# Expert feed-forward: the up-projection bias moves from a matmul on the tensor engine to an add on the vector engine

A Trainium2 kernel in raw Bass, reviewed for correctness before it was run.

## The reference

~~~python
import numpy as np
import jax
import jax.numpy as jnp
def _softmax(x, axis=-1):
    return jax.nn.softmax(x, axis=axis)
def _gelu(x):
    return jax.nn.gelu(x, approximate=True)
def _silu(x):
    return jax.nn.silu(x)
def _sigmoid(x):
    return jax.nn.sigmoid(x)
def _layernorm(x, axis=-1, eps=1e-05):
    m = jnp.mean(x, axis=axis, keepdims=True)
    v = jnp.var(x, axis=axis, keepdims=True)
    return (x - m) / jnp.sqrt(v + eps)
def _scatter_add(tgt, idx, src, axis=0):
    return tgt.at[idx].add(src)
def _segment_sum(src, seg, n):
    return jax.ops.segment_sum(src, seg, n)
kernel_name = 'mk_xattn_ffn_d1_seqx_r8_85533e'
def setup_inputs(seed: int=0):
    np.random.seed(seed)
    _w = jnp.asarray
    def _rec_inputs():
        import jax
        import jax.numpy as jnp
        _rk = jax.random.key(seed)
        x = -0.000125 + 0.9999 * jax.random.normal(jax.random.fold_in(_rk, 1), (8, 128, 128), jnp.float32)
        _lenS = 128 - jax.random.randint(jax.random.fold_in(_rk, 7), (8,), 0, max(1, 128 // 4) + 1, jnp.int32)
        _lenS2 = 128 - jax.random.randint(jax.random.fold_in(_rk, 8), (8,), 0, max(1, 128 // 4) + 1, jnp.int32)
        _ctx_1024P = jax.random.normal(jax.random.fold_in(_rk, 11), (8, 16, 128), jnp.float32)
        _ctx_1024c = jax.random.dirichlet(jax.random.fold_in(_rk, 511), 0.3 * jnp.ones((16,), jnp.float32), (8, 128))
        _ctx_1024t = jnp.einsum('bsk,bkd->bsd', _ctx_1024c, _ctx_1024P)
        _ctx_1024t = _ctx_1024t * jax.lax.rsqrt(jnp.mean(jnp.square(_ctx_1024t)) + 1e-12) * 0.953939
        ctx_1024 = -1.52775e-05 + 0.999936 * (_ctx_1024t + 0.3 * jax.random.normal(jax.random.fold_in(_rk, 611), (8, 128, 128), jnp.float32))
        return (x, ctx_1024)
    x, ctx_1024 = _rec_inputs()
    def _L0_xattn_setup():
        import jax, jax.numpy as jnp
        import numpy as np
        N_HEADS = 4
        IN_FEATURES = 128
        def _channel_attention(qm, km, vm, scale):
            b, n, c = qm.shape
            d = c // N_HEADS
            qh = qm.reshape(b, n, N_HEADS, d).transpose(0, 2, 3, 1)
            kh = km.reshape(b, n, N_HEADS, d).transpose(0, 2, 3, 1)
            vh = vm.reshape(b, n, N_HEADS, d).transpose(0, 2, 3, 1)
            scores = jnp.einsum('bhdn,bhen->bhde', qh, kh) * scale
            attn = jax.nn.softmax(scores, axis=-1)
            out = jnp.einsum('bhde,bhen->bhdn', attn, vh)
            return out.transpose(0, 3, 1, 2).reshape(b, n, c)
        key = jax.random.key(seed)
        ks = jax.random.split(key, 20)
        B, HW, C = (2, 2048, 128)
        inp = {'q': jax.random.normal(ks[0], (B, HW, C), dtype=jnp.float32), 'k': jax.random.normal(ks[1], (B, HW, C), dtype=jnp.float32), 'v': jax.random.normal(ks[2], (B, HW, C), dtype=jnp.float32)}
        names = ['wqg', 'bqg', 'wkg', 'bkg', 'wvg', 'bvg', 'wql', 'bql', 'wkl', 'bkl', 'wvl', 'bvl', 'wp', 'bp']
        for i, n in enumerate(names):
            inp[n] = jax.random.normal(ks[3 + i], (C,), dtype=jnp.float32)
        return inp
    _L0_xattn_all = _L0_xattn_setup()
    _L0_xattn_in = {k: v for k, v in _L0_xattn_all.items() if k in ('wqg', 'bqg', 'wkg', 'bkg', 'wvg', 'bvg', 'wql', 'bql', 'wkl', 'bkl', 'wvl', 'bvl', 'wp', 'bp')}
    del _L0_xattn_all
    def _L0_ffn_setup():
        import jax, jax.numpy as jnp
        import numpy as np
        B, S, D, F, E, K = (4, 256, 128, 512, 8, 2)
        key = jax.random.key(seed)
        ks = jax.random.split(key, 8)
        x = jax.random.normal(ks[0], (B, S, D), dtype=jnp.float32)
        router_w = jax.random.normal(ks[1], (E, D), dtype=jnp.float32) * 0.02
        w1_w = jax.random.normal(ks[2], (E, F, D), dtype=jnp.float32) * 0.02
        w1_b = jax.random.normal(ks[3], (E, F), dtype=jnp.float32) * 0.02
        w2_w = jax.random.normal(ks[4], (E, D, F), dtype=jnp.float32) * 0.02
        w2_b = jax.random.normal(ks[5], (E, D), dtype=jnp.float32) * 0.02
        wg_w = jax.random.normal(ks[6], (E, F, D), dtype=jnp.float32) * 0.02
        wg_b = jax.random.normal(ks[7], (E, F), dtype=jnp.float32) * 0.02
        return {'x': x, 'router_w': router_w, 'w1_w': w1_w, 'w1_b': w1_b, 'w2_w': w2_w, 'w2_b': w2_b, 'wg_w': wg_w, 'wg_b': wg_b}
    _L0_ffn_all = _L0_ffn_setup()
    _L0_ffn_in = {k: v for k, v in _L0_ffn_all.items() if k in ('router_w', 'w1_w', 'w1_b', 'w2_w', 'w2_b', 'wg_w', 'wg_b')}
    del _L0_ffn_all
    return {'x': x, 'ctx_1024': ctx_1024, 'L0_xattn_wqg': _L0_xattn_in['wqg'], 'L0_xattn_bqg': _L0_xattn_in['bqg'], 'L0_xattn_wkg': _L0_xattn_in['wkg'], 'L0_xattn_bkg': _L0_xattn_in['bkg'], 'L0_xattn_wvg': _L0_xattn_in['wvg'], 'L0_xattn_bvg': _L0_xattn_in['bvg'], 'L0_xattn_wql': _L0_xattn_in['wql'], 'L0_xattn_bql': _L0_xattn_in['bql'], 'L0_xattn_wkl': _L0_xattn_in['wkl'], 'L0_xattn_bkl': _L0_xattn_in['bkl'], 'L0_xattn_wvl': _L0_xattn_in['wvl'], 'L0_xattn_bvl': _L0_xattn_in['bvl'], 'L0_xattn_wp': _L0_xattn_in['wp'], 'L0_xattn_bp': _L0_xattn_in['bp'], 'L0_ffn_router_w': _L0_ffn_in['router_w'], 'L0_ffn_w1_w': _L0_ffn_in['w1_w'], 'L0_ffn_w1_b': _L0_ffn_in['w1_b'], 'L0_ffn_w2_w': _L0_ffn_in['w2_w'], 'L0_ffn_w2_b': _L0_ffn_in['w2_b'], 'L0_ffn_wg_w': _L0_ffn_in['wg_w'], 'L0_ffn_wg_b': _L0_ffn_in['wg_b']}
def reference(x, ctx_1024, L0_xattn_wqg, L0_xattn_bqg, L0_xattn_wkg, L0_xattn_bkg, L0_xattn_wvg, L0_xattn_bvg, L0_xattn_wql, L0_xattn_bql, L0_xattn_wkl, L0_xattn_bkl, L0_xattn_wvl, L0_xattn_bvl, L0_xattn_wp, L0_xattn_bp, L0_ffn_router_w, L0_ffn_w1_w, L0_ffn_w1_b, L0_ffn_w2_w, L0_ffn_w2_b, L0_ffn_wg_w, L0_ffn_wg_b):
    import jax
    import jax.numpy as jnp
    def _L0_xattn_ref(q, k, v, wqg, bqg, wkg, bkg, wvg, bvg, wql, bql, wkl, bkl, wvl, bvl, wp, bp):
        import jax, jax.numpy as jnp
        import numpy as np
        N_HEADS = 4
        IN_FEATURES = 128
        def _channel_attention(qm, km, vm, scale):
            b, n, c = qm.shape
            d = c // N_HEADS
            qh = qm.reshape(b, n, N_HEADS, d).transpose(0, 2, 3, 1)
            kh = km.reshape(b, n, N_HEADS, d).transpose(0, 2, 3, 1)
            vh = vm.reshape(b, n, N_HEADS, d).transpose(0, 2, 3, 1)
            scores = jnp.einsum('bhdn,bhen->bhde', qh, kh) * scale
            attn = jax.nn.softmax(scores, axis=-1)
            out = jnp.einsum('bhde,bhen->bhdn', attn, vh)
            return out.transpose(0, 3, 1, 2).reshape(b, n, c)
        scale = IN_FEATURES ** (-0.5)
        att_global = _channel_attention(q * wqg + bqg, k * wkg + bkg, v * wvg + bvg, scale)
        att_local = _channel_attention(q * wql + bql, k * wkl + bkl, v * wvl + bvl, scale)
        att = att_global + att_local
        return 2.0 * att * wp + bp
    def _L0_ffn_ref(x, router_w, w1_w, w1_b, w2_w, w2_b, wg_w, wg_b):
        import jax, jax.numpy as jnp
        import numpy as np
        B, S, D, F, E, K = (4, 256, 128, 512, 8, 2)
        probs = jax.nn.softmax(jnp.einsum('bsd,ed->bse', x, router_w), axis=-1)
        token_probs, probs_idx = jax.lax.top_k(probs, K)
        gates = jnp.sum(token_probs[..., None] * jax.nn.one_hot(probs_idx, E, dtype=x.dtype), axis=-2)
        gates_e = jnp.moveaxis(gates, -1, 0)
        def body(acc, params):
            w1w, w1b, w2w, w2b, wgw, wgb, g = params
            y = jax.nn.gelu(jnp.einsum('bsd,fd->bsf', x, wgw) + wgb, approximate=False)
            h = y * (jnp.einsum('bsd,fd->bsf', x, w1w) + w1b)
            out = jnp.einsum('bsf,df->bsd', h, w2w) + w2b
            return (acc + out * g[..., None], None)
        acc0 = jnp.zeros_like(x)
        out, _ = jax.lax.scan(body, acc0, (w1_w, w1_b, w2_w, w2_b, wg_w, wg_b, gates_e))
        return out
    x = x + _L0_xattn_ref(_layernorm(x, axis=-1), ctx_1024, ctx_1024, L0_xattn_wqg, L0_xattn_bqg, L0_xattn_wkg, L0_xattn_bkg, L0_xattn_wvg, L0_xattn_bvg, L0_xattn_wql, L0_xattn_bql, L0_xattn_wkl, L0_xattn_bkl, L0_xattn_wvl, L0_xattn_bvl, L0_xattn_wp, L0_xattn_bp)
    x = x + _L0_ffn_ref(_layernorm(x, axis=-1), L0_ffn_router_w, L0_ffn_w1_w, L0_ffn_w1_b, L0_ffn_w2_w, L0_ffn_w2_b, L0_ffn_wg_w, L0_ffn_wg_b)
    return x
_drawn_inputs = setup_inputs
def setup_inputs(seed=0):
    import zlib
    import numpy as np
    out = dict(_drawn_inputs(seed))
    spreads = {}
    factors = {'L0_ffn_router_w': 8.0,
     'L0_ffn_w1_w': 8.0,
     'L0_ffn_w1_b': 8.0,
     'L0_ffn_w2_w': 8.0,
     'L0_ffn_w2_b': 29.696,
     'L0_ffn_wg_w': 8.0,
     'L0_ffn_wg_b': 8.0}
    for name, (base, spread) in spreads.items():
        noise = np.random.default_rng([zlib.crc32(name.encode()), seed]).standard_normal(out[name].shape)
        drawn = base * np.exp(spread * noise) if base else spread * noise
        out[name] = jnp.asarray(drawn.astype(out[name].dtype))
    for name, factor in factors.items():
        out[name] = (out[name] * factor).astype(out[name].dtype)
    return out
~~~

## The kernel before

This version passed the check below.

Parts that the change does not touch are left out, as marked.

~~~python
from contextlib import ExitStack
import concourse.bass as bass
from concourse import mybir
F32 = mybir.dt.float32
F32R = mybir.dt.float32r
BF16 = mybir.dt.bfloat16
F16 = mybir.dt.float16
I32 = mybir.dt.int32
ALU = mybir.AluOpType
ACT = mybir.ActivationFunctionType
AX = mybir.AxisListType.X
P = 128
B = 8
D = 128
H = 4
HD = D // H
E = 8
F = 512
FC = F // P
K = 2
W3 = 2 * F + FC * D
BW = 2 * F + D
SMALL = 8 * HD + 5 + E + E * BW // P
PAIRS = K * B * P
T = (PAIRS + E * (P - 1)) // P
SCALE = float(D) ** -0.5
EPS = 1e-5
XG = 4
GN = 2
GB = B // GN
PARTS = 3
def program(nc, x, ctxn, ctxT, small_pack, bp_row, wpack, out):
    with ExitStack() as st:
        def sb(name, shape, dt=F32):
            return st.enter_context(nc.sbuf_tensor(name, shape, dt))
        def sem(name):
            return st.enter_context(nc.semaphore(name))
        def dram(name, shape, dt=F32):
            return nc.dram_tensor(name, shape, dt, kind="Internal").ap()
        tokens_dram = dram("tokens_dram", [P * B, D])
        results_dram = dram("results_dram", [PAIRS + T * P, D])
        parts_dram = dram("parts_dram", [PARTS, E * BW], BF16)
        ident = sb("ident", [P, P])
        ones = sb("ones", [P, P])
        ones_bf = sb("ones_bf", [P, P], BF16)
        before = sb("before", [P, P], BF16)
        lower = sb("lower", [P, E, E])
# ... lines 48 to 54 left out
        row_no = sb("row_no", [P, 1], I32)
        pick = sb("pick", [P, E, P], BF16)
        minus_half = sb("minus_half", [P, B])
        xs = sb("xs", [P, B, D])
        CW = D + 1
# ... lines 60 to 66 left out
        b_raw = small[:, 8 * HD + 5 + E:SMALL]
        bp = sb("bp", [1, D])
        xn = sb("xn", [P, B, D])
        x1 = sb("x1", [P, B, D])
# ... lines 71 to 113 left out
        past = sb("past", [P, E])
        cmp_t = sb("cmp_t", [P, T, E])
        expert = sb("expert", [P, T])
        expert_i = sb("expert_i", [P, T + 1], I32)
        in_tile = sb("in_tile", [P, K * B, T])
        tile_rhs = sb("tile_rhs", [P, K * B, 2, T], F16)
        lane_lhs = sb("lane_lhs", [P, K * B, P], F16)
        src = sb("src", [P, T])
        dst = sb("dst", [P, T])
        pad = sb("pad", [P, T])
        src_i = sb("src_i", [P, T], I32)
        dst_i = sb("dst_i", [P, T], I32)
        w_hi = sb("w_hi", [P, E, 2 * F], F32R)
        w_lo = sb("w_lo", [P, E, 2 * F], F32R)
        w_down = sb("w_down", [P, E, FC, 2, D], F32R)
        b_part = sb("b_part", [P, PARTS, E * BW // P], BF16)
        b_rest = sb("b_rest", [P, PARTS - 1, E * BW // P])
        b_rows = sb("b_rows", [P, BW], BF16)
        xg = sb("xg", [P, XG, D])
        xT_hi = sb("xT_hi", [D, 2, P], F32R)
        xT_lo = sb("xT_lo", [D, 2, P], F32R)
        act = sb("act", [P, 2, F])
        hid = sb("hid", [P, 2, F])
        hT_hi = sb("hT_hi", [P, 2, FC, P], F32R)
        hT_lo = sb("hT_lo", [P, 2, FC, P], F32R)
        y = sb("y", [P, 2, D])
        res = cc[:, 0:B * K * D].rearrange("p (b k d) -> p b k d", b=B, k=K)
        fin = xn
        ps = st.enter_context(nc.psum_tensor("ps", [P, 8, 512], F32))
        G = [ps[:, 2 * g:2 * g + 2, 0:2 * CW].rearrange("p k (b d) -> p k b d", d=CW) for g in range(GN)]
        CSUM = ps[:, 4:6, :].rearrange("p k (b d) -> p (k b) d", d=D)
        ATT = [ps[:, 6 + g, :].rearrange("p (b d) -> p b d", d=D) for g in range(GN)]
        XN2T = [ps[:, g, :].rearrange("p (b d) -> p b d", d=D) for g in range(GN)]
        LOGIT = [ps[:, 2 + g, 0:GB * E].rearrange("p (b e) -> p b e", e=E) for g in range(GN)]
        PLACE = ps[:, 4, 0:(B + 1) * E].rearrange("p (b e) -> p b e", e=E)
        INV = ps[:, 5, 0:2 * T].rearrange("p (c t) -> p c t", t=T)
        pG = [ps[:, 0, :], ps[:, 1, :]]
        pU = [ps[:, 2, :], ps[:, 3, :]]
        pH = [ps[:, 4, :].rearrange("p (c n) -> p c n", n=P), ps[:, 5, :].rearrange("p (c n) -> p c n", n=P)]
        pX = ps[:, 6, 0:P]
        pY = ps[:, 7, 0:2 * D]
        x_in = [sem("x_in0"), sem("x_in1")]
        c_in = sem("c_in"); cT_in = sem("cT_in"); small_in = sem("small_in")
        b_out = sem("b_out"); brow_in = sem("brow_in"); brow_zero = sem("brow_zero")
        bp_in = sem("bp_in")
        w_in = [sem(f"w_in{e}") for e in range(E)]
        w_hi_done = sem("w_hi_done"); w_lo_pool = sem("w_lo_pool"); w_lo_dve = sem("w_lo_dve")
        b_split = sem("b_split")
        pool_step = sem("pool_step"); dve_step = sem("dve_step")
        consts = sem("consts"); ones_bf_done = sem("ones_bf_done"); ident_done = sem("ident_done"); x1_stats = sem("x1_stats"); ones_col = sem("ones_col"); blk_zero = sem("blk_zero"); pick_done = sem("pick_done")
        factors = sem("factors"); csum_ps = sem("csum_ps"); csum_sb = sem("csum_sb")
        uq_done = sem("uq_done")
        var_done = sem("var_done"); rstd_done = sem("rstd_done"); nmr_done = sem("nmr_done")
        xn_dve = sem("xn_dve"); xn_act = sem("xn_act")
        g_ps = sem("g_ps"); g_act = sem("g_act"); xsum_sb = sem("xsum_sb"); t2_done = sem("t2_done")
        s_done = sem("s_done"); exp_done = sem("exp_done"); attn_done = sem("attn_done")
        r_done = sem("r_done"); mrT_done = sem("mrT_done"); blk_act = sem("blk_act"); blk_dve = sem("blk_dve")
        att_ps = sem("att_ps"); xn2_dve = sem("xn2_dve"); xn2_act = sem("xn2_act"); tokens_out = sem("tokens_out")
        x1_done = sem("x1_done")
        xn2T_ps = sem("xn2T_ps"); xn2T_sb = sem("xn2T_sb"); logit_ps = sem("logit_ps")
        logit_sb = sem("logit_sb"); pexp_done = sem("pexp_done")
        chosen_done = sem("chosen_done"); place_ps = sem("place_ps"); experts_done = sem("experts_done")
        lane_done = sem("lane_done"); in_tile_done = sem("in_tile_done"); tile_rhs_act = sem("tile_rhs_act"); tile_rhs_done = sem("tile_rhs_done")
        inv_ps = sem("inv_ps"); src_done = sem("src_done"); dst_done = sem("dst_done")
        gathered = [sem(f"gathered{i}") for i in range(XG)]
        scattered = [sem("scattered0"), sem("scattered1")]
        xT_ps = sem("xT_ps"); xT_hi_done = sem("xT_hi_done"); xT_lo_done = sem("xT_lo_done")
        gate_ps = sem("gate_ps"); up_ps = sem("up_ps"); act_done = sem("act_done"); hid_done = sem("hid_done")
        hT_ps = sem("hT_ps"); hT_hi_done = sem("hT_hi_done"); hT_lo_done = sem("hT_lo_done")
        y_ps = sem("y_ps"); y_done = sem("y_done")
        res_in = [sem(f"res_in{i}") for i in range(4)]
        fin_done = sem("fin_done"); out_done = sem("out_done")
        N_CONST = 9
        DVE_LOWS = (5, 6)
        def chunks(a):
            return a.rearrange("p (c d) -> p c d", d=D)
        def low_gate_up(eng, e):
            eng.wait_ge(w_hi_done, e + 1)
            return eng.tensor_tensor(w_lo[:, e, :], w_lo[:, e, :].bitcast(F32), w_hi[:, e, :].bitcast(F32), ALU.subtract)
        def low_down(eng, e):
            eng.wait_ge(w_hi_done, e + 1)
            return eng.tensor_tensor(w_down[:, e, :, 1, :], w_down[:, e, :, 1, :].bitcast(F32),
                                     w_down[:, e, :, 0, :].bitcast(F32), ALU.subtract)
        UNROLL = XG
        HEAD = 4
        TAIL = HEAD + (T - 1 - HEAD) // UNROLL * UNROLL
        def real(t):
            return not isinstance(t, int) or 0 <= t < T
        def again(t):
            return not isinstance(t, int) or t >= 2
        def pipeline(eng, turn):
            for s in range(-2, HEAD):
                turn(s, s % UNROLL, s % 2)
            with eng.Fori(HEAD, TAIL, UNROLL) as s:
                for i in range(UNROLL):
                    turn(s + i, i, i % 2)
            for s in range(TAIL, T + 2):
                turn(s, s % UNROLL, s % 2)
        block = st.enter_context(nc.Block())
        @block.sync
        def _(sp):
            sp.dma_start(xs[:, 0:GB, :], x[0:GB].rearrange("b n d -> n b d")).then_inc(x_in[0], 16)
            sp.dma_start(cn[:, :, 0:D], ctxn.rearrange("b n d -> n b d")).then_inc(c_in, 16)
            for e in range(E):
                sp.dma_start(w_lo[:, e, :].bitcast(F32), wpack[:, e, 0:2 * F]).then_inc(w_in[e], 16)
                sp.dma_start(w_down[:, e, :, 1, :].bitcast(F32), chunks(wpack[:, e, 2 * F:W3])).then_inc(w_in[e], 16)
                if e == 2:
                    sp.dma_start(cT, ctxT).then_inc(cT_in, 16)
            sp.wait_ge(b_split, 1)
            sp.dma_start(parts_dram.rearrange("j (p c) -> p j c", p=P), b_part[:]).then_inc(b_out, 16)
            sp.wait_ge(b_out, 16)
            sp.wait_ge(brow_zero, 1)
            sp.dma_start(b_rows[0:PARTS * E, :], parts_dram.rearrange("j (e c) -> (j e) c", e=E)).then_inc(brow_in, 16)
            tokens = tokens_dram.rearrange("(n b) d -> n b d", b=B)
            for g in range(GN):
                sp.wait_ge(xn2_dve, GB // 2 * (g + 1))
                sp.wait_ge(xn2_act, GB // 2 * (g + 1))
                gs = slice(g * GB, (g + 1) * GB)
                sp.dma_start(tokens[:, gs, :], xn2[:, gs, :]).then_inc(tokens_out, 16)
            sp.wait_ge(scattered[0], 16 * ((T + 1) // 2))
            sp.wait_ge(scattered[1], 16 * (T // 2))
            rows_of = results_dram[0:PAIRS, :].rearrange("(n b k) d -> n b k d", b=B, k=K)
            for i in range(0, 4, 2):
                sp.dma_start(res[:, 2 * i:2 * i + 2], rows_of[:, 2 * i:2 * i + 2]).then_inc(res_in[i], 16)
            for i in range(4):
                sp.wait_ge(fin_done, i + 1)
                sp.dma_start(out[2 * i:2 * i + 2].rearrange("b n d -> n b d"), fin[:, 2 * i:2 * i + 2, :]).then_inc(out_done, 16)
            sp.wait_ge(out_done, 64)
        @block.gpsimd
        def _(pool):
            done = [0]
            def step(ins):
                done[0] += 1
                ins.then_inc(pool_step, 1)
                pool.wait_ge(pool_step, done[0])
            def count(ap, pattern, base=0, per_row=0):
                pool.iota(ap, pattern, base=base, channel_multiplier=per_row,
                          allow_small_or_imprecise_dtypes=True).then_inc(consts, 1)
            pool.memset(ones_bf[:], 1.0).then_inc(ones_bf_done, 1)
            pool.memset(ones[:], 1.0).then_inc(ones_col, 1)
# ... lines 254 to 263 left out
            pool.iota(row_no[:], [[0, 1]], base=0, channel_multiplier=1).then_inc(ones_col, 1)
            count(tile_edge[:], [[P, T]])
            count(tile_no[:], [[1, T]])
            count(lane_no[:], [[1, P]])
            count(src_id[:], [[0, K], [1, B]], per_row=B)
            step(pool.memset(ident[:], 0.0))
            pool.affine_select(out=ident[:], in_=ident[:], compare_op=ALU.not_equal, fill=1.0, base=0,
                               pattern=[[-1, P]], channel_multiplier=1).then_inc(ident_done, 1)
            count(pad_row[:], [[P, T]], base=PAIRS + 1, per_row=1)
            count(rank_no[:], [[-1, E]], base=E)
            def low(e):
                low_gate_up(pool, e)
                low_down(pool, e).then_inc(w_lo_pool, 1)
            def inverse_root(n):
                g = n % GN
                pool.wait_ge(var_done, n + 1)
                gs = slice(g * GB, (g + 1) * GB)
                pool.tensor_tensor(rstd[:, gs], var[:, gs], minus_half[:, gs], ALU.pow).then_inc(rstd_done, 1)
            inverse_root(0)
            inverse_root(1)
            pool.wait_ge(factors, 1)
            pool.wait_ge(csum_sb, 4)
            for g in range(GN):
                cs = csum[:, g * GB:(g + 1) * GB].unsqueeze(1).to_broadcast([D, 2, GB, HD])
                pool.tensor_tensor(uq[:, g], cs, bqk[:].unsqueeze(2).to_broadcast([D, 2, GB, HD]),
                                   ALU.mult).then_inc(uq_done, 1)
            low(0)
            for g in range(GN):
                pool.wait_ge(attn_done, g + 1)
                pool.tensor_tensor(t2[:, g], s[:, g], row[:, 3].unsqueeze(2).to_broadcast([D, 2, GB, HD]),
                                   ALU.mult).then_inc(r_done, 1)
            low(1)
            low(2)
            inverse_root(2)
            inverse_root(3)
            low(3)
            low(4)
            low(7)
            pool.wait_ge(in_tile_done, 1)
            pool.tensor_tensor(tile_rhs[:, :, 0, :], in_tile[:],
                               src_id[:].rearrange("p k b -> p (k b)").unsqueeze(2).to_broadcast([P, K * B, T]),
                               ALU.mult).then_inc(tile_rhs_done, 1)
            def gather(t):
                if t >= XG:
                    pool.wait_ge(xT_ps, t + 1 - XG)
                pool.indirect_dma_start(xg[:, t % XG, :], None, tokens_dram,
                                        bass.IndirectOffsetOnAxis(ap=src_i[:, t:t + 1], axis=0)).then_inc(gathered[t % XG], 16)
            def scatter(t):
                pool.wait_ge(y_done, t + 1)
                pool.indirect_dma_start(results_dram, bass.IndirectOffsetOnAxis(ap=dst_i[:, t:t + 1], axis=0),
                                        y[:, t % 2, :], None).then_inc(scattered[t % 2], 16)
            pool.wait_ge(src_done, 1)
            pool.wait_ge(tokens_out, 32)
# ... lines 317 to 326 left out
        def _(sc):
            sc.dma_start(xs[:, GB:B, :], x[GB:B].rearrange("b n d -> n b d")).then_inc(x_in[1], 16)
            sc.dma_start(small[:], small_pack).then_inc(small_in, 16)
            sc.dma_start(bp[:], bp_row).then_inc(bp_in, 16)
            def high(e):
                sc.wait_ge(w_in[e], 32)
                sc.copy(w_hi[:, e, :], w_lo[:, e, :].bitcast(F32))
                sc.copy(w_down[:, e, :, 0, :], w_down[:, e, :, 1, :].bitcast(F32)).then_inc(w_hi_done, 1)
            def normed(src, dst, g, n, dst_done):
                sc.wait_ge(nmr_done, n + 1)
                for b in range(g * GB + 1, (g + 1) * GB, 2):
                    sc.activation(dst[:, b, :], src[:, b, :], ACT.Identity, bias=nmr[:, b:b + 1],
                                  scale=rstd[:, b:b + 1]).then_inc(dst_done, 1)
            for g in range(GN):
# ... lines 341 to 386 left out
            def turn(s, i, q):
                if real(s):
                    sc.wait_ge(gate_ps, s + 1)
                    if again(s):
                        sc.wait_ge(hid_done, s - 1)
                    sc.activation(act[:, q, :], pG[q], ACT.Gelu).then_inc(act_done, 1)
                if real(s - 1):
                    sc.wait_ge(hT_ps, s)
                    if again(s - 1):
                        sc.wait_ge(y_ps, s - 2)
                    sc.copy(hT_hi[:, 1 - q], pH[1 - q]).then_inc(hT_hi_done, 1)
                if real(s + 2):
                    sc.wait_ge(xT_ps, s + 3)
                    if again(s + 2):
                        sc.wait_ge(up_ps, s + 1)
                    sc.copy(xT_hi[:, q, :], pX).then_inc(xT_hi_done, 1)
            pipeline(sc, turn)
            sc.wait_ge(scattered[0], 16 * ((T + 1) // 2))
# ... lines 405 to 409 left out
        def _(v):
# ... lines 411 to 431 left out
            def variance(gs, n):
# ... lines 433 to 445 left out
                for g in gs:
                    after(last[g])
                    v.tensor_scalar(part(var, g), part(var, g), 1.0 / D, EPS, ALU.mult, ALU.add).then_inc(var_done, 1)
                    last[g] = mark(v.tensor_scalar(part(mean, g), part(mean, g), 0.5, None, ALU.mult))
            def normed(src, dst, g, n, dst_done):
                v.wait_ge(rstd_done, n + 1)
                after(last[g])
                v.scalar_tensor_tensor(out=part(nmr, g), in0=part(mean, g), scalar=-1.0, in1=part(rstd, g),
                                       op0=ALU.mult, op1=ALU.mult).then_inc(nmr_done, 1)
                for b in range(g * GB, (g + 1) * GB, 2):
                    v.tensor_scalar(dst[:, b, :], src[:, b, :], mean[:, b:b + 1], rstd[:, b:b + 1],
                                    ALU.subtract, ALU.mult).then_inc(dst_done, 1)
            def low(e):
                low_gate_up(v, e)
                low_down(v, e).then_inc(w_lo_dve, 1)
            v.memset(b_rows[:].bitcast(I32), 0).then_inc(brow_zero, 1)
            v.memset(blk[:].rearrange("p g m b d -> p (g m b d)"), 0.0).then_inc(blk_zero, 1)
            v.memset(chosen[:, B, :], 0.0)
# ... lines 464 to 473 left out
            factor(bqk, 0, 2, 1.0)
            v.tensor_scalar(bq_sum[:], col[:, 2:4], float(P), None, ALU.mult).then_inc(factors, 1)
            factor(wqk, 0, 0, 1.0)
            for g in range(GN):
# ... lines 478 to 502 left out
            for g in range(GN):
                v.tensor_tensor(t2[:, g], qsum[:, :, g * GB:(g + 1) * GB].unsqueeze(3).to_broadcast([D, 2, GB, HD]),
                                by_head(row[:, 1]), ALU.mult).then_inc(t2_done, 1)
            def ctx_part(g):
                v.wait_ge(uq_done, g + 1)
# ... lines 508 to 525 left out
            for g in range(GN):
                after(last[g])
                v.tensor_tensor(flat(s, g), flat(s, g), over(rsum, g), ALU.mult).then_inc(attn_done, 1)
            for g in range(GN):
                v.wait_ge(attn_done, g + 1)
# ... lines 531 to 574 left out
            def wide(a, g):
                return part(a, g).unsqueeze(2).to_broadcast([P, GB, E])
            for g in range(GN):
                v.wait_ge(logit_sb, g + 1)
                last[g] = mark(v.scalar_tensor_tensor(out=part(key, g), in0=part(logit, g), scalar=0.0, in1=ranks,
                                                      op0=ALU.is_equal, op1=ALU.mult))
            both(lambda g: v.tensor_reduce(part(kmax, g), part(key, g), AX, ALU.max))
            both(lambda g: v.tensor_tensor(part(mask[:, 0], g), part(key, g), wide(kmax, g), ALU.is_equal))
            both(lambda g: v.scalar_tensor_tensor(out=part(second, g), in0=part(mask[:, 0], g), scalar=-3.0e38,
                                                  in1=part(logit, g), op0=ALU.mult, op1=ALU.add))
            both(lambda g: v.tensor_reduce(part(lmax, g), part(second, g), AX, ALU.max))
            both(lambda g: v.tensor_tensor(part(key, g), part(second, g), wide(lmax, g), ALU.is_equal))
            both(lambda g: v.tensor_tensor(part(key, g), part(key, g), ranks, ALU.mult))
            both(lambda g: v.tensor_reduce(part(kmax, g), part(key, g), AX, ALU.max))
            both(lambda g: v.tensor_tensor(part(mask[:, 1], g), part(key, g), wide(kmax, g), ALU.is_equal))
            for g in range(GN):
                after(last[g])
                v.tensor_tensor(part(chosen, g), part(mask[:, 0], g), part(mask[:, 1], g), ALU.add).then_inc(chosen_done, 1)
            for g in range(GN):
                v.wait_ge(pexp_done, g + 1)
                last[g] = mark(v.tensor_reduce(part(psum_e, g), part(prob, g), AX, ALU.add))
            v.wait_ge(place_ps, 1)
            step(v.tensor_tensor(cmp[:], PLACE[:, B, :].unsqueeze(2).to_broadcast([P, E, B]),
                                 tile_edge[:, 0:B].unsqueeze(1).to_broadcast([P, E, B]), ALU.is_gt))
            step(v.tensor_reduce(ntile[:], cmp[:], AX, ALU.add))
            step(v.tensor_tensor(cmp[:], lower_p[:], ntile[:].unsqueeze(1).to_broadcast([P, E, E]), ALU.mult))
            step(v.tensor_reduce(first[:], cmp[:], AX, ALU.add))
            step(v.tensor_tensor(place[:], PLACE[:, 0:B, :], first[:].unsqueeze(1).to_broadcast([P, B, E]), ALU.add))
            step(v.tensor_tensor(prod[:], mask[:], place[:].unsqueeze(1).to_broadcast([P, K, B, E]), ALU.mult))
            with nc.allow_low_precision(reason="whole numbers under 2^24"):
                step(v.tensor_reduce(slot_i[:].rearrange("p (k b) -> p k b", k=K), prod[:], AX, ALU.add))
            k = mark(v.tensor_scalar(tile_i[:], slot_i[:], 7, None, ALU.logical_shift_right))
            lane = mark(v.tensor_scalar(lane_i[:], slot_i[:], P - 1, None, ALU.bitwise_and))
            after(k)
            v.tensor_tensor(in_tile[:], tile_i[:].unsqueeze(2).to_broadcast([P, K * B, T]),
                            tile_no[:].unsqueeze(1).to_broadcast([P, K * B, T]), ALU.is_equal).then_inc(in_tile_done, 1)
            after(lane)
            for m in range(K * B):
                v.tensor_scalar(lane_lhs[:, m, :], lane_no[:], lane_i[:, m:m + 1], None, ALU.is_equal).then_inc(lane_done, 1)
            v.wait_ge(inv_ps, 1)
            v.tensor_copy(src_i[:], INV[:, 0, :]).then_inc(src_done, 1)
            step(v.scalar_tensor_tensor(out=past[:], in0=ntile[:], scalar=float(P), in1=first[:], op0=ALU.mult, op1=ALU.add))
            step(v.tensor_tensor(cmp_t[:], tile_edge[:].unsqueeze(2).to_broadcast([P, T, E]),
                                 past[:].unsqueeze(1).to_broadcast([P, T, E]), ALU.is_ge))
            step(v.tensor_reduce(expert[:], cmp_t[:], AX, ALU.add))
            v.tensor_scalar(expert_i[:, 0:T], expert[:], E - 1.0, None, ALU.min).then_inc(experts_done, 1)
            low(DVE_LOWS[1])
            step(v.tensor_copy(dst[:], INV[:, 1, :]))
            mark(v.scalar_tensor_tensor(out=pad[:], in0=dst[:], scalar=0.0, in1=pad_row[:], op0=ALU.is_equal, op1=ALU.mult))
            step(v.scalar_tensor_tensor(out=dst[:], in0=INV[:, 0, :], scalar=2.0, in1=dst[:], op0=ALU.mult, op1=ALU.add))
            step(v.tensor_tensor(dst[:], dst[:], pad[:], ALU.add))
            v.tensor_scalar(dst_i[:], dst[:], 1.0, None, ALU.subtract).then_inc(dst_done, 1)
            def turn(s, i, q):
                if real(s):
                    v.wait_ge(up_ps, s + 1)
                    v.wait_ge(act_done, s + 1)
                    if again(s):
                        v.wait_ge(hT_ps, s - 1)
                    v.tensor_tensor(hid[:, q, :], pU[q], act[:, q, :], ALU.mult).then_inc(hid_done, 1)
                if real(s - 1):
                    v.wait_ge(hT_hi_done, s)
                    if again(s - 1):
                        v.wait_ge(y_ps, s - 2)
                    v.tensor_tensor(hT_lo[:, 1 - q], pH[1 - q], hT_hi[:, 1 - q].bitcast(F32),
                                    ALU.subtract).then_inc(hT_lo_done, 1)
                if real(s + 2):
                    v.wait_ge(xT_hi_done, s + 3)
                    if again(s + 2):
                        v.wait_ge(up_ps, s + 1)
                    v.tensor_tensor(xT_lo[:, q, :], pX, xT_hi[:, q, :].bitcast(F32), ALU.subtract).then_inc(xT_lo_done, 1)
                if real(s - 2):
                    v.wait_ge(y_ps, s - 1)
                    if again(s - 2):
                        v.wait_ge(scattered[q], (s - 2 - q) * 8)
                    v.tensor_reduce(y[:, q, :], pY.rearrange("p (c d) -> p d c", c=2), AX, ALU.add).then_inc(y_done, 1)
            pipeline(v, turn)
            step(v.reciprocal(psum_e[:], psum_e[:]))
            step(v.tensor_tensor(prob[:], prob[:], psum_e[:].unsqueeze(2).to_broadcast([P, B, E]), ALU.mult))
            step(v.tensor_tensor(gated[:], mask[:], prob[:].unsqueeze(1).to_broadcast([P, K, B, E]), ALU.mult))
            step(v.tensor_reduce(gate[:], gated[:], AX, ALU.add))
            for i in range(4):
                v.wait_ge(res_in[i], 16)
                for b in (2 * i, 2 * i + 1):
                    k = mark(v.scalar_tensor_tensor(out=fin[:, b, :], in0=res[:, b, 0, :], scalar=gate[:, 0, b:b + 1],
                                                    in1=x1[:, b, :], op0=ALU.mult, op1=ALU.add))
                after(k)
                for b in (2 * i, 2 * i + 1):
                    ins = v.scalar_tensor_tensor(out=fin[:, b, :], in0=res[:, b, 1, :], scalar=gate[:, 1, b:b + 1],
                                                 in1=fin[:, b, :], op0=ALU.mult, op1=ALU.add)
                ins.then_inc(fin_done, 1)
        @block.tensor
        def _(pe):
            def warm(n, bank):
                for _ in range(n):
                    pe.matmul(ps[:, bank, :], ones_bf[:], ones_bf[:].unsqueeze(1).to_broadcast([P, 4, P]), start=True, stop=True)
            pe.wait_ge(ones_bf_done, 1)
            warm(10, 6)
            pe.wait_ge(ones_col, 3)
            pe.wait_ge(c_in, 16)
            def ctx_sums(g):
                pe.matmul(ps[:, 4 + g, :], ones[:], cn[:, g * GB:(g + 1) * GB, 0:D], start=True, stop=True).then_inc(csum_ps, 1)
            ctx_sums(0)
            for b in range(B):
                pe.wait_ge((xn_dve, xn_act)[b % 2], b // 2 + 1)
                pe.matmul(G[b // GB][:, b % GB // 2, b % 2, :], xn[:, b, :], cn[:, b, :], start=True, stop=True).then_inc(g_ps, 1)
            ctx_sums(1)
            pe.wait_ge(bp_in, 16)
            for g in range(GN):
                pe.matmul(ATT[g], ones[0:1, :], bp[:].unsqueeze(1).to_broadcast([1, GB, D]), start=True, stop=False)
            pe.wait_ge(ident_done, 1)
            for g in range(GN):
                pe.wait_ge(x_in[g], 16)
                pe.matmul(ATT[g], ident[:], xs[:, g * GB:(g + 1) * GB, :], start=False, stop=False)
            pe.wait_ge(cT_in, 16)
            pe.wait_ge(csum_sb, 4)
            pe.wait_ge(s_done, 1)
            warm(16, 4)
            for g in range(GN):
                pe.wait_ge(blk_dve, 2 * (g + 1))
                pe.wait_ge(blk_act, 2 * (g + 1))
                pe.matmul(ps[:, 6 + g, :], ones[:], blk[:, g, 1].rearrange("p b d -> p (b d)"), start=False, stop=False)
                for b in range(GB):
                    mm = pe.matmul(ATT[g][:, b, :], cT[:, g * GB + b, :], blk[:, g, 0, b, :], start=False, stop=(b == GB - 1))
                mm.then_inc(att_ps, 1)
            warm(8, 4)
            for g in range(GN):
# ... lines 701 to 705 left out
                for b in range(GB):
                    mm = pe.matmul(LOGIT[g][:, b, :], xn2T[:, g * GB + b, :], rw[:], start=True, stop=True)
                mm.then_inc(logit_ps, 1)
            pe.wait_ge(consts, N_CONST)
            pe.wait_ge(chosen_done, GN)
            pe.matmul(PLACE, before[:], chosen[:], start=True, stop=False)
            for b in range(B):
                mm = pe.matmul(PLACE[:, b + 1:B + 1, :], ones_bf[:],
                               chosen[:, b, :].unsqueeze(1).to_broadcast([P, B - b, E]), start=False, stop=(b == B - 1))
            mm.then_inc(place_ps, 1)
            pe.wait_ge(x1_done, GN)
            warm(10, 7)
            pe.wait_ge(tile_rhs_done, 1)
            pe.wait_ge(tile_rhs_act, K)
            for m in range(K * B):
                pe.wait_ge(lane_done, m + 1)
                mm = pe.matmul(INV, lane_lhs[:, m, :], tile_rhs[:, m], start=(m == 0), stop=(m == K * B - 1))
            mm.then_inc(inv_ps, 1)
            warm(12, 7)
            pe.wait_ge(experts_done, 1)
            pe.wait_ge(brow_in, 16)
            pe.wait_ge(pick_done, 1)
            pe.wait_ge(w_lo_pool, E - len(DVE_LOWS))
            pe.wait_ge(w_lo_dve, len(DVE_LOWS))
            def expert_of(t):
                return nc.values_load(expert_i[0:1, bass.ds(t, 1)], engines=(mybir.EngineType.PE,), min_val=0, max_val=E - 1,
                                      skip_runtime_bounds_check_because="a count of at most E, cut to E - 1")
            def turn(s, i, q):
                e_down = expert_of(s - 2) if real(s - 2) else None
                if real(s - 1):
                    pe.wait_ge(hid_done, s)
                    if again(s - 1):
                        pe.wait_ge(hT_lo_done, s - 2)
                    for c in range(FC):
                        mm = pe.transpose(pH[1 - q][:, c, :], hid[:, 1 - q, c * P:(c + 1) * P], ident[:])
                    mm.then_inc(hT_ps, 1)
                if real(s - 2):
                    e = e_down
                    pe.wait_ge(hT_lo_done, s - 1)
                    if again(s - 1):
                        pe.wait_ge(y_done, s - 2)
                    for c in range(FC):
                        pe.matmul(pY, hT_hi[:, q, c, :], w_down[:, e, c].rearrange("p h d -> p (h d)"),
                                  start=(c == 0), stop=False)
                    for c in range(FC):
                        pe.matmul(pY[:, 0:D], hT_lo[:, q, c, :], w_down[:, e, c, 0, :], start=False, stop=False)
                    pe.matmul(pY[:, 0:D], pick[:, e, :], b_rows[:, 2 * F:BW], start=False, stop=True).then_inc(y_ps, 1)
                if real(s + 2):
                    x = (i + 2) % XG
                    pe.wait_ge(gathered[x], (s + 2 - x) * (16 // XG) + 16)
                    if again(s + 3):
                        pe.wait_ge(xT_lo_done, s + 2)
                    pe.transpose(pX, xg[:, x, :], ident[:]).then_inc(xT_ps, 1)
                if real(s + 1):
                    e = expert_of(s + 1)
                    pe.wait_ge(xT_lo_done, s + 2)
                    for c0, psum, used, ready in ((0, pG[1 - q], act_done, gate_ps), (F, pU[1 - q], hid_done, up_ps)):
                        if again(s + 1):
                            pe.wait_ge(used, s)
                        pe.matmul(psum, pick[:, e, :], b_rows[:, c0:c0 + F], start=True, stop=False)
                        pe.matmul(psum, xT_hi[:, 1 - q, :], w_lo[:, e, c0:c0 + F], start=False, stop=False)
                        pe.matmul(psum, xT_hi[:, 1 - q, :], w_hi[:, e, c0:c0 + F], start=False, stop=False)
                        pe.matmul(psum, xT_lo[:, 1 - q, :], w_hi[:, e, c0:c0 + F], start=False, stop=True).then_inc(ready, 1)
            pipeline(pe, turn)
def kernel(**inputs):
    import numpy as np
    import concourse.bacc as bacc
    from concourse.bass_utils import run_bass_kernel_spmd as run
    a = {k.replace("L0_xattn_", "").replace("L0_ffn_", ""): np.asarray(v) for k, v in inputs.items()}
    cols = np.stack([a[k] for k in ("wqg", "wql", "bqg", "bql", "wp")], axis=1)
    rows = np.stack([a[k].reshape(H, HD) for k in ("wkg", "wkl", "bkg", "bkl", "wvg", "wvl", "bvg", "bvl")], axis=1)
    rows = np.repeat(rows.reshape(H, 8 * HD), HD, axis=0)
    wpack = np.concatenate([
        a["wg_w"].transpose(2, 0, 1), a["w1_w"].transpose(2, 0, 1),
        a["w2_w"].reshape(E, D, FC, P).transpose(3, 0, 2, 1).reshape(P, E, FC * D)], axis=2)
    bias = np.concatenate([a["wg_b"], a["w1_b"], a["w2_b"]], axis=1)
    arrays = {
        "x": a["x"], "ctxn": a["ctx_1024"], "ctxT": a["ctx_1024"].transpose(2, 0, 1),
        "small_pack": np.concatenate([rows, cols, a["router_w"].T, bias.reshape(P, E * BW // P)], axis=1),
        "bp_row": a["bp"].reshape(1, D), "wpack": wpack,
    }
    arrays = {k: np.ascontiguousarray(v) for k, v in arrays.items()}
    nc = bacc.Bacc("TRN2", target_bir_lowering=False, num_devices=1)
    args = [nc.dram_tensor(k, v.shape, F32, kind="ExternalInput").ap() for k, v in arrays.items()]
    out = nc.dram_tensor("out", (B, P, D), F32, kind="ExternalOutput").ap()
    program(nc, *args, out)
    r = run(nc, [arrays], core_ids=[0])
    return r.results[0]["out"]
~~~

## The change

The change takes the up-projection bias out of the PSUM accumulation, so each tile needs one fewer 512-column matmul. The bias is loaded once as fp32, broadcast to all partitions in `b_up`. For each tile the vector engine loads that tile's expert number, adds `b_up[:, e, :]` to the up projection in PSUM, and multiplies the sum by the activated gate. The PSUM bank of the up projection is now released by the add, and the packed bf16 bias rows shrink to the gate and down biases. One of the GpSimd weight-residual jobs is also split, so the second layer norm's inverse roots start earlier.

~~~diff
--- before.py
+++ after.py
@@ -18,9 +18,9 @@
 F = 512
 FC = F // P
 K = 2
 W3 = 2 * F + FC * D
-BW = 2 * F + D
+BW = F + D
 SMALL = 8 * HD + 5 + E + E * BW // P
 PAIRS = K * B * P
 T = (PAIRS + E * (P - 1)) // P
 SCALE = float(D) ** -0.5
@@ -28,9 +28,9 @@
 XG = 4
 GN = 2
 GB = B // GN
 PARTS = 3
-def program(nc, x, ctxn, ctxT, small_pack, bp_row, wpack, out):
+def program(nc, x, ctxn, ctxT, small_pack, bp_row, up_bias, wpack, out):
     with ExitStack() as st:
         def sb(name, shape, dt=F32):
             return st.enter_context(nc.sbuf_tensor(name, shape, dt))
         def sem(name):
@@ -125,11 +125,13 @@
         dst_i = sb("dst_i", [P, T], I32)
         w_hi = sb("w_hi", [P, E, 2 * F], F32R)
         w_lo = sb("w_lo", [P, E, 2 * F], F32R)
         w_down = sb("w_down", [P, E, FC, 2, D], F32R)
+        b_up = sb("b_up", [P, E, F])
         b_part = sb("b_part", [P, PARTS, E * BW // P], BF16)
         b_rest = sb("b_rest", [P, PARTS - 1, E * BW // P])
         b_rows = sb("b_rows", [P, BW], BF16)
+        up = sb("up", [P, F])
         xg = sb("xg", [P, XG, D])
         xT_hi = sb("xT_hi", [D, 2, P], F32R)
         xT_lo = sb("xT_lo", [D, 2, P], F32R)
         act = sb("act", [P, 2, F])
@@ -154,9 +156,9 @@
         pY = ps[:, 7, 0:2 * D]
         x_in = [sem("x_in0"), sem("x_in1")]
         c_in = sem("c_in"); cT_in = sem("cT_in"); small_in = sem("small_in")
         b_out = sem("b_out"); brow_in = sem("brow_in"); brow_zero = sem("brow_zero")
-        bp_in = sem("bp_in")
+        bp_in = sem("bp_in"); b_up_in = sem("b_up_in"); up_done = sem("up_done")
         w_in = [sem(f"w_in{e}") for e in range(E)]
         w_hi_done = sem("w_hi_done"); w_lo_pool = sem("w_lo_pool"); w_lo_dve = sem("w_lo_dve")
         b_split = sem("b_split")
         pool_step = sem("pool_step"); dve_step = sem("dve_step")
@@ -208,8 +210,11 @@
                 for i in range(UNROLL):
                     turn(s + i, i, i % 2)
             for s in range(TAIL, T + 2):
                 turn(s, s % UNROLL, s % 2)
+        def expert_of(eng, t):
+            return nc.values_load(expert_i[0:1, bass.ds(t, 1)], engines=(eng.engine,), min_val=0, max_val=E - 1,
+                                  skip_runtime_bounds_check_because="a count of at most E, cut to E - 1")
         block = st.enter_context(nc.Block())
         @block.sync
         def _(sp):
             sp.dma_start(xs[:, 0:GB, :], x[0:GB].rearrange("b n d -> n b d")).then_inc(x_in[0], 16)
@@ -218,8 +223,10 @@
                 sp.dma_start(w_lo[:, e, :].bitcast(F32), wpack[:, e, 0:2 * F]).then_inc(w_in[e], 16)
                 sp.dma_start(w_down[:, e, :, 1, :].bitcast(F32), chunks(wpack[:, e, 2 * F:W3])).then_inc(w_in[e], 16)
                 if e == 2:
                     sp.dma_start(cT, ctxT).then_inc(cT_in, 16)
+            sp.dma_start(b_up[:].rearrange("p e f -> p (e f)"),
+                         up_bias.rearrange("e f -> (e f)").unsqueeze(0).to_broadcast([P, E * F])).then_inc(b_up_in, 16)
             sp.wait_ge(b_split, 1)
             sp.dma_start(parts_dram.rearrange("j (p c) -> p j c", p=P), b_part[:]).then_inc(b_out, 16)
             sp.wait_ge(b_out, 16)
             sp.wait_ge(brow_zero, 1)
@@ -292,11 +299,12 @@
                 pool.wait_ge(attn_done, g + 1)
                 pool.tensor_tensor(t2[:, g], s[:, g], row[:, 3].unsqueeze(2).to_broadcast([D, 2, GB, HD]),
                                    ALU.mult).then_inc(r_done, 1)
             low(1)
-            low(2)
+            low_gate_up(pool, 2)
             inverse_root(2)
             inverse_root(3)
+            low_down(pool, 2).then_inc(w_lo_pool, 1)
             low(3)
             low(4)
             low(7)
             pool.wait_ge(in_tile_done, 1)
@@ -625,13 +633,16 @@
             step(v.tensor_tensor(dst[:], dst[:], pad[:], ALU.add))
             v.tensor_scalar(dst_i[:], dst[:], 1.0, None, ALU.subtract).then_inc(dst_done, 1)
             def turn(s, i, q):
                 if real(s):
+                    e = expert_of(v, s)
                     v.wait_ge(up_ps, s + 1)
+                    v.tensor_tensor(up[:], pU[q], b_up[:, e, :], ALU.add).then_inc(up_done, 1)
                     v.wait_ge(act_done, s + 1)
                     if again(s):
                         v.wait_ge(hT_ps, s - 1)
-                    v.tensor_tensor(hid[:, q, :], pU[q], act[:, q, :], ALU.mult).then_inc(hid_done, 1)
+                    v.wait_ge(up_done, s + 1)
+                    v.tensor_tensor(hid[:, q, :], up[:], act[:, q, :], ALU.mult).then_inc(hid_done, 1)
                 if real(s - 1):
                     v.wait_ge(hT_hi_done, s)
                     if again(s - 1):
                         v.wait_ge(y_ps, s - 2)
@@ -646,8 +657,10 @@
                     v.wait_ge(y_ps, s - 1)
                     if again(s - 2):
                         v.wait_ge(scattered[q], (s - 2 - q) * 8)
                     v.tensor_reduce(y[:, q, :], pY.rearrange("p (c d) -> p d c", c=2), AX, ALU.add).then_inc(y_done, 1)
+            v.wait_ge(b_up_in, 16)
+            v.wait_ge(experts_done, 1)
             pipeline(v, turn)
             step(v.reciprocal(psum_e[:], psum_e[:]))
             step(v.tensor_tensor(prob[:], prob[:], psum_e[:].unsqueeze(2).to_broadcast([P, B, E]), ALU.mult))
             step(v.tensor_tensor(gated[:], mask[:], prob[:].unsqueeze(1).to_broadcast([P, K, B, E]), ALU.mult))
@@ -726,13 +739,10 @@
             pe.wait_ge(brow_in, 16)
             pe.wait_ge(pick_done, 1)
             pe.wait_ge(w_lo_pool, E - len(DVE_LOWS))
             pe.wait_ge(w_lo_dve, len(DVE_LOWS))
-            def expert_of(t):
-                return nc.values_load(expert_i[0:1, bass.ds(t, 1)], engines=(mybir.EngineType.PE,), min_val=0, max_val=E - 1,
-                                      skip_runtime_bounds_check_because="a count of at most E, cut to E - 1")
             def turn(s, i, q):
-                e_down = expert_of(s - 2) if real(s - 2) else None
+                e_down = expert_of(pe, s - 2) if real(s - 2) else None
                 if real(s - 1):
                     pe.wait_ge(hid_done, s)
                     if again(s - 1):
                         pe.wait_ge(hT_lo_done, s - 2)
@@ -748,23 +758,24 @@
                         pe.matmul(pY, hT_hi[:, q, c, :], w_down[:, e, c].rearrange("p h d -> p (h d)"),
                                   start=(c == 0), stop=False)
                     for c in range(FC):
                         pe.matmul(pY[:, 0:D], hT_lo[:, q, c, :], w_down[:, e, c, 0, :], start=False, stop=False)
-                    pe.matmul(pY[:, 0:D], pick[:, e, :], b_rows[:, 2 * F:BW], start=False, stop=True).then_inc(y_ps, 1)
+                    pe.matmul(pY[:, 0:D], pick[:, e, :], b_rows[:, F:BW], start=False, stop=True).then_inc(y_ps, 1)
                 if real(s + 2):
                     x = (i + 2) % XG
                     pe.wait_ge(gathered[x], (s + 2 - x) * (16 // XG) + 16)
                     if again(s + 3):
                         pe.wait_ge(xT_lo_done, s + 2)
                     pe.transpose(pX, xg[:, x, :], ident[:]).then_inc(xT_ps, 1)
                 if real(s + 1):
-                    e = expert_of(s + 1)
+                    e = expert_of(pe, s + 1)
                     pe.wait_ge(xT_lo_done, s + 2)
-                    for c0, psum, used, ready in ((0, pG[1 - q], act_done, gate_ps), (F, pU[1 - q], hid_done, up_ps)):
+                    for c0, psum, used, ready in ((0, pG[1 - q], act_done, gate_ps), (F, pU[1 - q], up_done, up_ps)):
                         if again(s + 1):
                             pe.wait_ge(used, s)
-                        pe.matmul(psum, pick[:, e, :], b_rows[:, c0:c0 + F], start=True, stop=False)
-                        pe.matmul(psum, xT_hi[:, 1 - q, :], w_lo[:, e, c0:c0 + F], start=False, stop=False)
+                        if c0 == 0:
+                            pe.matmul(psum, pick[:, e, :], b_rows[:, 0:F], start=True, stop=False)
+                        pe.matmul(psum, xT_hi[:, 1 - q, :], w_lo[:, e, c0:c0 + F], start=(c0 > 0), stop=False)
                         pe.matmul(psum, xT_hi[:, 1 - q, :], w_hi[:, e, c0:c0 + F], start=False, stop=False)
                         pe.matmul(psum, xT_lo[:, 1 - q, :], w_hi[:, e, c0:c0 + F], start=False, stop=True).then_inc(ready, 1)
             pipeline(pe, turn)
 def kernel(**inputs):
@@ -777,13 +788,13 @@
     rows = np.repeat(rows.reshape(H, 8 * HD), HD, axis=0)
     wpack = np.concatenate([
         a["wg_w"].transpose(2, 0, 1), a["w1_w"].transpose(2, 0, 1),
         a["w2_w"].reshape(E, D, FC, P).transpose(3, 0, 2, 1).reshape(P, E, FC * D)], axis=2)
-    bias = np.concatenate([a["wg_b"], a["w1_b"], a["w2_b"]], axis=1)
+    bias = np.concatenate([a["wg_b"], a["w2_b"]], axis=1)
     arrays = {
         "x": a["x"], "ctxn": a["ctx_1024"], "ctxT": a["ctx_1024"].transpose(2, 0, 1),
         "small_pack": np.concatenate([rows, cols, a["router_w"].T, bias.reshape(P, E * BW // P)], axis=1),
-        "bp_row": a["bp"].reshape(1, D), "wpack": wpack,
+        "bp_row": a["bp"].reshape(1, D), "up_bias": a["w1_b"], "wpack": wpack,
     }
     arrays = {k: np.ascontiguousarray(v) for k, v in arrays.items()}
     nc = bacc.Bacc("TRN2", target_bir_lowering=False, num_devices=1)
     args = [nc.dram_tensor(k, v.shape, F32, kind="ExternalInput").ap() for k, v in arrays.items()]
~~~

## The check

The check is the build for the chip, then a run in the instruction-level simulator with its race detector on. The run must end, and the outputs must be finite and agree with the reference within bounds. The ways it can end:

A. it passes
B. a data race: two accesses to the same memory (SBUF, PSUM or DRAM) that nothing orders, a PSUM bank conflict among them
C. a semaphore race: a wait that different increments can meet, or an increment or clear that is not ordered with a wait and can change what the wait sees
D. deadlock or hang: instructions wait on each other for ever, whether the build finds the cycle, the simulator stops, or the run times out
E. NaN or inf turns up in an output or on the way
F. wrong values: finite, but they differ from the reference by more than the check allows
G. a read of memory that was never written or still holds another tile's data, or an access out of bounds
H. the build refuses the kernel: no space, an operand or instruction that the hardware rules do not allow, or a check of the builder such as low-precision accumulation
I. the chip stops the program with an error

## The review, before the run

**PSUM banks `pU` (2 and 3).** PE writes tile t = s+1 into `pU[1 - q]` after `pe.wait_ge(used, s)`, with `used` now `up_done`.
- The previous user of that bank is tile t-2. Its add brings `up_done` to t-1 = s, so the count is exact.
- The only reader left is `v.tensor_tensor(up[:], pU[q], b_up[:, e, :], ALU.add)`, behind `v.wait_ge(up_ps, s + 1)`. `hid` now reads SBUF, so releasing on `up_done` is enough.
- For tiles 0 and 1, `again` is false. For tile 2 the wait is `up_done >= 1`.

**Accumulation flags.** The gate keeps its bias matmul with `start=True`, then `start=(c0 > 0)` is False. The up group has no bias matmul, and its `w_lo` matmul starts with True. Each group opens once and owns a whole bank.

**Single buffer `up`.** This place deserves the least trust among the orderings.
- The add-to-multiply read-after-write is closed by `v.wait_ge(up_done, s + 1)`.
- The next turn's add overwrites `up` with no wait on the previous multiply. `up_ps >= s+2` implies only `hid_done >= s`.
- Both are instructions on the in-order vector queue. The version that passed has the same pattern: `mark(...)` on `pad` reads `dst`, and the next instruction writes `dst` with no wait between them. This should be accepted.

**`hid`, `act` and deadlock.** `hid_done` still follows the multiply. ACT's `hid_done, s - 1`, PE's `hid_done, s` and the vector engine's `hT_ps, s - 1` keep their meaning. The vector turn waits for what it waited for before, plus its own earlier increment. PE's replaced wait is weaker than the old one. No cycle appears.

**Expert number on the vector engine.** `expert_i` is written by the vector engine itself, and `v.wait_ge(experts_done, 1)` before `pipeline` orders the register load. With T = 23, HEAD = 4 and TAIL = 20, the loop covers 4 to 19 and `real(s)` stops at 22. Every column read lies in the written `0:T`. The value is cut to E-1, so `b_up[:, e, :]` stays inside its tensor. PE already uses the same load and dynamic index.

**`b_up`.** One DMA writes all 128 × 4096 elements from a stride-0 DRAM source. `v.wait_ge(b_up_in, 16)` covers it. SP issues it before `sp.wait_ge(b_split, 1)`, so nothing holds it back. Rows are 16 KiB and no dtype changes.

**Packed bias.** BW = 640, so E*BW/P = 40 exactly. `bias` is `[wg_b, w2_b]`. The gate reads `0:F`, the down projection reads `F:BW`, and the 24 rows of `b_rows` are 640 wide. The `I32` bitcast for the memset has an even count. The order of `arrays` matches the new `program` signature.

**GpSimd split.** `w_lo_pool` receives increments for experts 0, 1, 2, 3, 4 and 7. That is six, equal to `E - len(DVE_LOWS)`. `low_gate_up(pool, 2)` has no increment but precedes `low_down(pool, 2)` on the same queue, as inside `low`. `inverse_root(2)` still waits on `var_done`.

**Numerics.** The up bias is now added in fp32 instead of three bf16 parts. `pU` has tokens on partitions and features along the free axis, which matches the broadcast layout.

**SBUF space.** `b_up` adds 16 KiB per partition and `up` 2 KiB, while the smaller bias buffers return about 1.6 KiB. The weights take 96 KiB. With the visible buffers and an allowance for the omitted ones, the total is about 198 to 205 KiB. The Trainium skill's page on SBUF gives about 208 KiB usable. It appears to fit, but the omitted declarations make this the main remaining doubt. The build also depends on `eng.engine` being the attribute `values_load` expects.

Chances: A 83%, B 4%, C 1%, D 1%, E 1%, F 2%, G 1%, H 6%, I 1%.

Forecast: A

## The result

The version failed with a data race.

~~~text
RaceCondition: Single-core race (core 0)
WRITE(up) without proper synchronization with prior op READ(up) which is DVE instruction #184, but this WRITE is only synchronized with DVE instructions through #183.
Prior Instruction I-880 : DVE TensorTensor wait:S[up_done]>=1 out=[dt.float32@hid_set:[[1024, 128], [1, 512]]] in=[dt.float32@up_set:[[512, 128], [1, 512]], dt.float32@act_set:[[1024, 128], [1, 512]]] op=AluOpType.mult  update:S[hid_done]++1
Current Instruction I-888 : DVE TensorTensor out=[dt.float32@up_set:[[512, 128], [1, 512]]] in=[dt.float32@ps_set+1536:[[4096, 128], [1, 512]], dt.float32@b_up_set:R[DVE_tmp_893][[4096, 128], [1, 512]]] op=AluOpType.add  update:S[up_done]++1
~~~

## The repair

A later version passed the same check. Against the failing version:

~~~diff
--- before.py
+++ after.py
@@ -124,19 +124,18 @@
         src_i = sb("src_i", [P, T], I32)
         dst_i = sb("dst_i", [P, T], I32)
         w_hi = sb("w_hi", [P, E, 2 * F], F32R)
         w_lo = sb("w_lo", [P, E, 2 * F], F32R)
         w_down = sb("w_down", [P, E, FC, 2, D], F32R)
         b_up = sb("b_up", [P, E, F])
         b_part = sb("b_part", [P, PARTS, E * BW // P], BF16)
         b_rest = sb("b_rest", [P, PARTS - 1, E * BW // P])
         b_rows = sb("b_rows", [P, BW], BF16)
-        up = sb("up", [P, F])
         xg = sb("xg", [P, XG, D])
         xT_hi = sb("xT_hi", [D, 2, P], F32R)
         xT_lo = sb("xT_lo", [D, 2, P], F32R)
         act = sb("act", [P, 2, F])
         hid = sb("hid", [P, 2, F])
         hT_hi = sb("hT_hi", [P, 2, FC, P], F32R)
         hT_lo = sb("hT_lo", [P, 2, FC, P], F32R)
         y = sb("y", [P, 2, D])
         res = cc[:, 0:B * K * D].rearrange("p (b k d) -> p b k d", b=B, k=K)
@@ -630,24 +629,24 @@
             step(v.tensor_copy(dst[:], INV[:, 1, :]))
             mark(v.scalar_tensor_tensor(out=pad[:], in0=dst[:], scalar=0.0, in1=pad_row[:], op0=ALU.is_equal, op1=ALU.mult))
             step(v.scalar_tensor_tensor(out=dst[:], in0=INV[:, 0, :], scalar=2.0, in1=dst[:], op0=ALU.mult, op1=ALU.add))
             step(v.tensor_tensor(dst[:], dst[:], pad[:], ALU.add))
             v.tensor_scalar(dst_i[:], dst[:], 1.0, None, ALU.subtract).then_inc(dst_done, 1)
             def turn(s, i, q):
                 if real(s):
                     e = expert_of(v, s)
                     v.wait_ge(up_ps, s + 1)
-                    v.tensor_tensor(up[:], pU[q], b_up[:, e, :], ALU.add).then_inc(up_done, 1)
-                    v.wait_ge(act_done, s + 1)
                     if again(s):
                         v.wait_ge(hT_ps, s - 1)
+                    v.tensor_tensor(hid[:, q, :], pU[q], b_up[:, e, :], ALU.add).then_inc(up_done, 1)
+                    v.wait_ge(act_done, s + 1)
                     v.wait_ge(up_done, s + 1)
-                    v.tensor_tensor(hid[:, q, :], up[:], act[:, q, :], ALU.mult).then_inc(hid_done, 1)
+                    v.tensor_tensor(hid[:, q, :], hid[:, q, :], act[:, q, :], ALU.mult).then_inc(hid_done, 1)
                 if real(s - 1):
                     v.wait_ge(hT_hi_done, s)
                     if again(s - 1):
                         v.wait_ge(y_ps, s - 2)
                     v.tensor_tensor(hT_lo[:, 1 - q], pH[1 - q], hT_hi[:, 1 - q].bitcast(F32),
                                     ALU.subtract).then_inc(hT_lo_done, 1)
                 if real(s + 2):
                     v.wait_ge(xT_hi_done, s + 3)
                     if again(s + 2):
~~~

## Which parts matter

Each of these was run through the same check:

- only the part of the repair at lines 639 to 644 (from `v.tensor_tensor(up[:], pU[q], b_up[:, e, :], ALU.add).then_inc(up_done`) of the failing version: passed the check

## Why

The fault is the new scratch buffer `up`. It has a single copy, it is written and read once per tile, and no wait makes the next tile's write follow the previous tile's read.

In the failing version the vector engine's turn for tile s runs `v.tensor_tensor(up[:], pU[q], b_up[:, e, :], ALU.add).then_inc(up_done, 1)`. After some waits it runs `v.tensor_tensor(hid[:, q, :], up[:], act[:, q, :], ALU.mult).then_inc(hid_done, 1)`. The wait `v.wait_ge(up_done, s + 1)` orders the multiply after its own add. No wait orders the add of tile s+1 after the multiply of tile s, which would need `hid_done` at s+1 or something that implies it.

The message can be placed exactly.
- The prior instruction waits for `up_done` at 1 and writes `hid` at offset 0. It is the multiply of tile 0.
- The current instruction reads `ps` at offset 1536. That is 3 × 512, hence bank 3, which is `pU[1]`. It is the add of tile 1.
- The write is "only synchronized with DVE instructions through #183", one short of the multiply, #184. This fits #183 being the add of tile 0, whose completion the vector engine waited for through `up_done`.

The cross-engine chain does not help. The add of tile 1 waits for `up_ps` at 2, which PE raises at the end of its turn 0. There `real(s - 1)` is false, so PE has not yet waited on `hid_done`. The vector engine's other waits between the two instructions are `xT_hi_done` at 3, which ACT reaches without `hid_done`, and `up_ps` at 1, which was met before the add of tile 0.

Later turns have the same gap. PE raises `up_ps` to s+2 in turn s, having waited only for `hid_done` at s, which covers multiplies up to tile s-1. The vector engine's wait on `hT_hi_done` in turn s also reaches only tile s-1.

The repair that counts is at lines 639 to 644, which passed alone. The sum now goes to `hid[:, q, :]`, and the multiply works in place.
- Consecutive tiles use different halves of `hid`.
- The half comes round again at tile s+2. Its add now stands behind `hT_ps` at s+1, which the transposes of tile s raise. PE ran them after `hid_done` reached s+1, so the multiply of tile s has finished.
- The `hT_ps` wait moved ahead of the add, which is now the first writer of that half.
- `up_done` still orders add and multiply.

This is a cure: a chain of semaphores that the kernel already had now orders the two accesses. Deleting the declaration of `up` only frees 2 KiB per partition. The GpSimd split, the narrower bias rows, the `b_up` load and PE's wait on `up_done` stay in the passing version.

A wait for `hid_done` at s before the add would also order the reuse of `up`; not run.

The evidence does not settle why the pair on `pad` and `dst` passed. There a vector write with no wait shown follows a vector read of `dst`, and the body of `mark` is left out. It also does not show whether the failing version's numbers were right.

## On a chip

Harm on a chip is not shown and looks unlikely, since the vector queue is first-in first-out and by the code at least one other vector instruction stands between the multiply of one tile and the add of the next. The Trainium skill's VectorE page warns that the drain between two vector operations is no data fence, but its measurements are of a read after a write, not a write after a read. No run on a chip is shown.

## The review in hindsight

The review found the exact gap: "The next turn's add overwrites `up` with no wait on the previous multiply. `up_ps >= s+2` implies only `hid_done >= s`." The count was right, and it named the place as the least trusted. It then dismissed it with "Both are instructions on the in-order vector queue" and "The version that passed has the same pattern", gave B 4% and forecast A.

The step that went wrong was taking one accepted pair, `pad` reading `dst` and the next instruction writing it, as a rule that the detector accepts any write after a read on one queue. Why that pair passed was not known.

The changed code spoke against queue order as synchronisation. `v.wait_ge(up_done, s + 1)` makes the vector engine wait on its own earlier instruction, and the `step` printed for GpSimd does the same on that engine. The order that the detector counted here was a semaphore value that something waits for. By the review's own count, no wait reached the multiply of tile s before the add of tile s+1.

## What to carry to other kernels

When a change puts a scratch buffer between two instructions of one engine inside a loop, check two orders: the read after the write, and the next trip's write after this trip's read. In this run the race detector did not take the queue's order alone as proof of the second. One way to look for it is a buffer with more copies and a chain that already protects it, with the wait ahead of the first write, as `hid` and `hT_ps` do here; another, not run here, is a wait on the reader's own semaphore. Count the chosen wait again for each trip. One similar pair that passed does not close a gap whose count has come up one short.
